# A change to a kernel

A Trainium2 kernel in raw Bass. Each change is traced through the code before it is run; then its result is given, and at the end why.

## The inputs

The reference program's inputs, by name, type and shape:

~~~text
L0_attn_x: float32 [8, 512, 128]
L0_attn_W_write: float32 [128, 128]
L0_attn_W_gate: float32 [1, 128]
L0_attn_W_out: float32 [128, 128]
L0_attn_W_beta: float32 [1, 128]
L0_attn_W_alpha: float32 [1, 128]
L0_attn_dt_bias: float32 [1]
L0_attn_A_log: float32 [1]
L0_ffn_Wqkv: float32 [6, 128, 3072]
L0_ffn_q_scale: float32 [6, 64]
L0_ffn_k_scale: float32 [6, 64]
L0_ffn_Wo: float32 [6, 1024, 128]
L0_ffn_ln_g: float32 [6, 128]
L0_ffn_ln_b: float32 [6, 128]
L0_ffn_W1: float32 [6, 128, 682]
L0_ffn_b1: float32 [6, 682]
L0_ffn_W2: float32 [6, 341, 128]
L0_ffn_b2: float32 [6, 128]
L1_attn_wq: float32 [128, 1, 128]
L1_attn_wk: float32 [128, 1, 128]
L1_attn_wv: float32 [128, 1, 128]
L1_attn_wo: float32 [1, 128, 128]
L1_ffn_Wg: float32 [128, 8]
L1_ffn_bg: float32 [8]
L1_ffn_W1: float32 [8, 128, 512]
L1_ffn_b1: float32 [8, 512]
L1_ffn_W2: float32 [8, 512, 128]
L1_ffn_b2: float32 [8, 128]
L2_attn_Wqk: float32 [128, 128]
L2_attn_bqk: float32 [128]
L2_attn_Wv: float32 [128, 128]
L2_attn_bv: float32 [128]
L2_attn_gamma: float32 [2, 128]
L2_attn_beta: float32 [2, 128]
L2_attn_rel_emb: float32 [32, 1]
L2_ffn_router_w: float32 [128, 8]
L2_ffn_router_b: float32 [8]
L2_ffn_W1: float32 [8, 128, 512]
L2_ffn_b1: float32 [8, 512]
L2_ffn_W2: float32 [8, 512, 128]
L2_ffn_b2: float32 [8, 128]
L3_attn_Wq: float32 [128, 128]
L3_attn_bq: float32 [128]
L3_attn_Wk: float32 [128, 128]
L3_attn_bk: float32 [128]
L3_attn_Wv: float32 [128, 128]
L3_attn_bv: float32 [128]
L3_attn_Wo: float32 [128, 128]
L3_attn_bo: float32 [128]
L3_ffn_Wg: float32 [8, 128]
L3_ffn_W1: float32 [8, 128, 512]
L3_ffn_b1: float32 [8, 512]
L3_ffn_W2: float32 [8, 512, 128]
L3_ffn_b2: float32 [8, 128]
~~~

## The kernel

This version passes the check below. Parts that the changes do not touch are left out, as marked.

~~~python
import math
import numpy as np
import concourse.bass as bass
from concourse import mybir
from contextlib import ExitStack
F32 = mybir.dt.float32
F32R = mybir.dt.float32r
BF16 = mybir.dt.bfloat16
I32 = mybir.dt.int32
ALU = mybir.AluOpType
ACT = mybir.ActivationFunctionType
AX = mybir.AxisListType.X
P = 128
SEQS = 8
TOKENS = 512
# ... lines 16 to 36 left out
class Normaliser:
    def __init__(self, nc, ph, g, banks, x_hat=None):
        self.nc, self.g, self.turned = nc, g, banks
# ... lines 40 to 44 left out
        self.wait_taken, self.stats_ready, self.aggregated, self.var_ready, self.rstd_ready, self.x_hat_ready, self.turned_ready, self.xh_ready = (
            ph.sem(f"ln_{n}") for n in ("wait_taken", "stats_ready", "aggregated", "var_ready", "rstd_ready", "x_hat_ready", "turned_ready", "xh_ready"))
# ... lines 47 to 51 left out
    def vector(self, dve):
        nc, g, at = self.nc, self.g, self.at
        with dve.Fori(1, SEQS // 2 + 1) as pair:
            def tile(i, t):
                return g.X[:, bass.ds(pair * 2 + (i - 2), 1), t * P:(t + 1) * P]
            for i in range(2):
                for t in range(TILES):
                    last = nc.vector.bn_stats(self.stats[:, i, t, :].unsqueeze(1), tile(i, t))
                last.then_inc(self.stats_ready, 1)
            for i in range(2):
                dve.wait_ge(self.stats_ready, at(pair, i))
# ... lines 63 to 65 left out
                last.then_inc(self.aggregated, 1)
                dve.wait_ge(self.aggregated, at(pair, i))
                nc.vector.tensor_scalar(self.var_eps[:, i], self.mean_var[:, i, :, 1], LN_EPS, None, ALU.add).then_inc(self.var_ready, 1)
# ... lines 69 to 77 left out
    def gpsimd(self, pool):
        nc, g, at = self.nc, self.g, self.at
        with pool.Fori(1, SEQS // 2 + 1) as pair:
            for i in range(2):
                pool.wait_ge(self.var_ready, at(pair, i))
# ... lines 83 to 95 left out
    def scalar(self, act):
        nc, g, at = self.nc, self.g, self.at
        act.sem_inc(self.xh_ready, 2)
        with act.Fori(1, SEQS // 2 + 1) as pair:
            for i in range(2):
                act.wait_ge(self.turned_ready, at(pair, i) + 2)
                act.sem_inc(self.wait_taken, 1)
                nc.scalar.copy(g.XH[:, bass.ds(pair * 2 + (i - 2), 1), :], self.turned[i][:].unsqueeze(1)).then_inc(self.xh_ready, 1)
        self.finished(act)
def moe_phase(nc, g, name, w, gelu, top2):
    E, FC = 8, 4
# ... lines 107 to 110 left out
    CHUNKS, AHEAD, BUFS = 4, 6, 8
    LOGITS, LISTS = 6, 7
    RANKS, TOTALS = 2, 3
    def body(ph):
        w1 = ph.sb("w1", [P, E, FC, P])
        wt_hi, wt_lo = (ph.sb(n, [P, 2, FC, P], F32R) for n in ("wt_hi", "wt_lo"))
        w2 = ph.sb("w2", [P, E, FC, P])
# ... lines 118 to 157 left out
        made = ph.sb("made", [P, BUFS, P])
        xt_hi, xt_lo = (ph.sb(n, [P, 2, P], F32R) for n in ("xt_hi", "xt_lo"))
        hid = ph.sb("hid", [P, 2, FC, P])
        back = [v[:].rearrange("p e b f -> p (e b) f") for v in (w1, w2)]
        bank = ph.ps("bank", [P, 8, 512])
        names = ["small_loaded", "w1_loaded", "w2_loaded", "b1_loaded", "router_turned", "router_ready", "stats_ready", "aggregated", "var_ready",
                 "rstd_ready", "shift_ready", "rows_ready", "rows_stored", "turned", "xh_ready", "wt_hi_ready", "wt_lo_ready",
# ... lines 165 to 183 left out
        def of(s):
            return slice(s * TILES, (s + 1) * TILES)
# ... lines 186 to 190 left out
        with nc.Block() as block:
            @block.sync
            def _(sp):
# ... lines 194 to 208 left out
                sp.dma_start(w2[:], w["w2"].rearrange("e (b f) d -> f e b d", f=P)).then_inc(q["w2_loaded"], 16)
# ... lines 210 to 212 left out
            def _(act):
                for s in range(SEQS):
                    act.wait_ge(q["shift_ready"], s + 1)
# ... lines 216 to 223 left out
                for c in range(CHUNKS):
                    part = slice(c * SPAN, (c + 1) * SPAN)
# ... lines 226 to 265 left out
            def _(pe):
# ... lines 267 to 277 left out
                def logits(s):
# ... lines 279 to 281 left out
                    for t in range(s * TILES, (s + 1) * TILES):
                        last = nc.tensor.matmul(bank[:, LOGITS, t * E:(t + 1) * E], g.XH[:, s, (t % TILES) * P:(t % TILES + 1) * P], wg[:], start=True, stop=True)
# ... lines 284 to 318 left out
                def down(j):
# ... lines 320 to 323 left out
                    for b in range(FC):
                        last = nc.tensor.matmul(bank[:, 6 + j % 2, 0:P], hid[:, j % 2, b, :], w2[:, bass.ds(e, 1), b, :], start=(b == 0), stop=(b == FC - 1))
# ... lines 326 to 335 left out
            def _(pool):
                for s in range(SEQS):
                    pool.wait_ge(q["var_ready"], s + 1)
                    nc.gpsimd.tensor_tensor(rstd[:, of(s)], var_eps[:, of(s)], g.minus_half[:, 0:TILES], ALU.pow).then_inc(q["rstd_ready"], 1)
                pool.wait_ge(q["small_loaded"], SMALL_LOADS)
                for c in range(CHUNKS):
                    part = slice(c * SPAN, (c + 1) * SPAN)
# ... lines 343 to 351 left out
                def send(j):
                    pool.wait_ge(q["y_ready"], j + 1)
                    nc.gpsimd.indirect_dma_start(g.y_rows, bass.IndirectOffsetOnAxis(ap=put[:, j:j + 1], axis=0),
                                                 made[:, j % BUFS, :], None).then_inc(sent[j % BUFS], 16)
# ... lines 356 to 363 left out
            def _(dve):
                def row_stats(s):
                    for t in range(s * TILES, (s + 1) * TILES):
                        last = nc.vector.bn_stats(stats[:, t, :], token(t))
                    last.then_inc(q["stats_ready"], 1)
                def row_variance(s):
                    dve.wait_ge(q["stats_ready"], s + 1)
                    for t in range(s * TILES, (s + 1) * TILES):
                        last = nc.vector.bn_aggr(mean_var[:, t, :], stats[:, t, :])
                    last.then_inc(q["aggregated"], 1)
                    dve.wait_ge(q["aggregated"], s + 1)
                    nc.vector.tensor_scalar(var_eps[:, of(s)], mean_var[:, of(s), 1], LN_EPS, None, ALU.add).then_inc(q["var_ready"], 1)
                def row_shift(s):
                    dve.wait_ge(q["rstd_ready"], s + 1)
                    nc.vector.scalar_tensor_tensor(shift[:, of(s)], mean_var[:, of(s), 0], -1.0, rstd[:, of(s)], ALU.mult, ALU.mult).then_inc(q["shift_ready"], 1)
                def copy_rows(s):
                    dve.wait_ge(q["turned"], s + 1)
                    nc.vector.tensor_copy(g.XH[:, s, :], bank[:, s % 2, :]).then_inc(q["xh_ready"], 1)
# ... lines 382 to 459 left out
                for c in range(CHUNKS):
                    part = slice(c * SPAN, (c + 1) * SPAN)
# ... lines 462 to 493 left out
                def finish(j, e):
# ... lines 495 to 497 left out
                    nc.vector.tensor_tensor(made[:, j % BUFS, :], bank[:, 6 + j % 2, 0:P], b2[:, bass.ds(e, 1), :].rearrange("p a d -> p (a d)"), ALU.add).then_inc(q["y_ready"], 1)
# ... lines 499 to 519 left out
def softmax_attention_phase(nc, g, name, w, causal_only):
    rope = causal_only
    Q_BANK, ROT_BANK, K_BANK, SCORE, TURNED, OUT = 0, 1, 2, (3, 4), 5, (6, 7)
    def body(ph):
# ... lines 524 to 555 left out
        bank = ph.ps("bank", [P, 8, TOKENS])
        names = ["loaded", "rot_ready", "stats_ready", "aggregated", "var_ready", "rstd_ready", "shift_ready", "x_hat_ready", "x_turned", "xs_ready",
# ... lines 558 to 565 left out
        def after(eng, key, count):
            if count > 0:
                eng.wait_ge(q[key], count)
        def nth(s, t):
            return s * TILES + t + 1
        def is_seq(s):
            return 0 <= s < SEQS
        with nc.Block() as block:
            @block.sync
            def _(sp):
                for dst, key in ((wq, "wq"), (wk, "wk"), (wv, "wv"), (wo, "wo"), (mask, "mask")):
                    sp.dma_start(dst[:], w[key]).then_inc(q["loaded"], 16)
# ... lines 578 to 580 left out
                else:
                    for i, key in enumerate(("bq", "bk", "bv")):
                        sp.dma_start(bias[:, i:i + 1], w[key].unsqueeze(1)).then_inc(q["loaded"], 16)
                    sp.dma_start(bo[:], w["bo"].partition_broadcast(P)).then_inc(q["loaded"], 16)
            @block.scalar
            def _(act):
# ... lines 587 to 601 left out
                def key(s):
# ... lines 603 to 616 left out
                def normalise(s):
                    act.wait_ge(q["shift_ready"], s + 1)
# ... lines 619 to 626 left out
                for s in range(-2, SEQS):
# ... lines 628 to 637 left out
                    if is_seq(s + 1) and not rope:
                        key(s + 1)
# ... lines 640 to 746 left out
            def _(pool):
# ... lines 748 to 751 left out
                for s in range(-2, SEQS):
                    if is_seq(s + 2):
                        pool.wait_ge(q["var_ready"], s + 3)
# ... lines 755 to 760 left out
            def _(dve):
# ... lines 762 to 782 left out
                def row_stats(s):
                    after(dve, "aggregated", s)
                    for t in range(TILES):
                        last = nc.vector.bn_stats(stats[:, t, :], g.X[:, s, t * P:(t + 1) * P])
                    last.then_inc(q["stats_ready"], 1)
                    dve.wait_ge(q["stats_ready"], s + 1)
                    for t in range(TILES):
                        last = nc.vector.bn_aggr(mean_var[:, t, :], stats[:, t, :])
                    last.then_inc(q["aggregated"], 1)
                    dve.wait_ge(q["aggregated"], s + 1)
                    after(dve, "rstd_ready", s)
                    nc.vector.tensor_scalar(var_eps[:], mean_var[:, :, 1], LN_EPS, None, ALU.add).then_inc(q["var_ready"], 1)
                def row_shift(s):
                    dve.wait_ge(q["rstd_ready"], s + 1)
                    after(dve, "x_hat_ready", s)
                    nc.vector.scalar_tensor_tensor(shift[:], mean_var[:, :, 0], -1.0, rstd[:], ALU.mult, ALU.mult).then_inc(q["shift_ready"], 1)
# ... lines 799 to 837 left out
def chunk_attention_phase(nc, g, name, w):
    PAIRS = SEQS // 2
    SPAN = 2 * P - 1
    def body(ph):
# ... lines 842 to 877 left out
        with nc.Block() as block:
# ... lines 879 to 892 left out
            def _(act):
# ... lines 894 to 897 left out
                with act.Fori(1, PAIRS + 1) as pair:
                    def at(i):
                        return (pair - 1) * 2 + (i + 1)
                    for i in range(2):
                        nc.scalar.copy(xs[:, i], g.XH[:, bass.ds(pair * 2 + (i - 2), 1), :].rearrange("p a t -> p (a t)")).then_inc(q["xs_ready"], 1)
# ... lines 903 to 997 left out
def local_transformer_phase(nc, g, name, w):
    LAYERS, HEADS, HD, BLOCK, WIN, BACK = 6, 16, 64, 32, 64, 32
    INNER = HEADS * HD
    CH = INNER // P
    HIDDEN = 341
    HCH = [(0, P), (P, P), (2 * P, HIDDEN - 2 * P)]
# ... lines 1004 to 1010 left out
    FFN_TURN, FFN_BACK, FFN_HIDDEN, FFN_OUT = (6, 7), 6, (6, 7, 3), 3
    def body(ph):
# ... lines 1013 to 1018 left out
        w2 = sb("w2", [P, 3, P])
        b1 = sb("b1", [P, 6])
        ln = sb("ln", [P, 3])
# ... lines 1022 to 1034 left out
        inv_norm = sb("inv_norm", [P, 2 * HEADS])
        q_t = sb("q_t", [P, CH, P])
        k_t = sb("k_t", [P, CH, BACK + TOKENS])
        scores = sb("scores", [P, CH, 2, WIN])
        top = sb("top", [P, 2, CH])
        probs_t = sb("probs_t", [P, CH, P])
        v_tile = sb("v_tile", [P, 2, CH, HD + 1])
        vals = sb("vals", [P, 2, BLOCKS, CH, HD + 1])
        inv_sum = sb("inv_sum", [P, 2, 2, 4])
        att = sb("att", [P, INNER])
        att_t = sb("att_t", [P, CH, P])
        y_tok = sb("y_tok", [P, TOKENS])
        stats = sb("stats", [P, TILES, 6])
        mean_var = sb("mean_var", [P, TILES, 2])
        var_eps = sb("var_eps", [P, TILES])
        rstd = sb("rstd", [P, TILES])
        shift = sb("shift", [P, TILES])
        y_hat = sb("y_hat", [P, TOKENS])
        xn = sb("xn", [P, TOKENS])
        gates = sb("gates", [P, 3, TOKENS])
        table_pick = sb("table_pick", [P, 3])
        bank = ph.ps("bank", [P, 8, TOKENS])
        per_tile = {"scores_done": 1, "v_projected": 1, "qk_projected": 2, "probs_turned": 1, "qk_turned": 2, "out_turned": 1, "pv_done": 2, "wo_done": 1,
                    "exp_done": 1, "v_copied": 1, "squared": 2, "probs_t_ready": 1, "qkt_copied": 2, "out_copied": 1,
# ... lines 1059 to 1067 stand in the diff
        vals_loaded = [ph.sem(f"vals_loaded{i}") for i in range(2)]
        split_hi, split_lo = ph.sem("split_hi"), ph.sem("split_lo")
        masks_ready, tables_ready, pads_ready = ph.sem("masks_ready"), ph.sem("tables_ready"), ph.sem("pads_ready")
        CONST_LOADS, FFN_LOADS = 16 * 4, 16 * 11
        PE_MADE = ("scores_done", "v_projected", "qk_projected", "probs_turned", "qk_turned", "out_turned", "pv_done", "wo_done",
                   "ffn_turned", "ffn_back", "gate_done", "a_done", "w2_done")
        ACT_MADE = ("exp_done", "v_copied", "squared", "probs_t_ready", "qkt_copied", "out_copied", "ys_hi_ready", "y_tok_ready", "y_hat_ready", "xn_ready", "gelu_done",
                    "logs_ready", "inv_norms_ready")
        DVE_MADE = ("max_ready", "centred", "products_ready", "norms_ready", "sums_inverted", "att_ready", "y_added",
                    "stats_ready", "aggregated", "var_ready", "shift_ready", "prod_ready", "seq_done")
        POOL_MADE = ("rotated", "norms_guarded", "qk_normed", "ys_ready", "rstd_ready")
        def credit(eng, made):
            for k in made:
                eng.sem_inc(q[k], per_tile[k] * TILES if k in per_tile else per_seq[k] * 2)
        def tile(key, m, k=None):
            c = per_tile[key]
            return (m + TILES) * c + (c if k is None else k)
        def seq(key, n, k=None):
            c = per_seq[key]
            return (n + 2) * c + (c if k is None else k)
        def vals_at(m, seen):
            own = sum(16 * 2 * BLOCKS for i in range(m % 2, m + 1, 2))
            return own + sum(16 * 2 for i in range(1 - m % 2, seen + 1, 2) if (i + 1) % TILES)
        def is_tile(m):
# ... lines 1092 to 1097 stand in the diff
            return buf[:, a * INNER:(a + 1) * INNER].rearrange("p (h d) -> p h d", d=HD)
        norm = Normaliser(nc, ph, g, [bank[:, 0, :], bank[:, 1, :]], rot[:].rearrange("p (i t) -> p i t", i=4)[:, 0:2])
        with nc.Block() as block:
            @block.sync
            def _(sp):
                sp.dma_start(base[:], w["rotary"]).then_inc(consts_loaded, 16)
                sp.dma_start(band[:], w["band"]).then_inc(consts_loaded, 16)
                for i, key in enumerate(("q_scale", "k_scale")):
                    sp.dma_start(scales[:, i].rearrange("p l d -> p (l d)"), w[key].rearrange("l d -> (l d)").partition_broadcast(P)).then_inc(consts_loaded, 16)
                def load_wqkv(layer):
                    sp.wait_ge(split_lo, 3 * layer)
                    sp.dma_start(stage[:], w["Wqkv"][layer]).then_inc(wqkv_loaded, 16)
                def load_wo(layer):
                    sp.wait_ge(q["wo_done"], tile("wo_done", layer * PER_LAYER - 1))
                    sp.dma_start(wo[:], w["Wo"][layer].rearrange("(c p) d -> p c d", p=P)).then_inc(wo_loaded, 16)
                def load_ffn(layer):
                    sp.wait_ge(q["seq_done"], seq("seq_done", layer * SEQS - 1))
                    sp.dma_start(w1[:], w["W1"][layer]).then_inc(ffn_loaded, 16)
                    sp.dma_start(w2[:, 0:2], w["W2"][layer, 0:2 * P].rearrange("(c p) d -> p c d", p=P)).then_inc(ffn_loaded, 16)
                    sp.dma_start(w2[0:HIDDEN - 2 * P, 2], w["W2"][layer, 2 * P:HIDDEN]).then_inc(ffn_loaded, 16)
                    for i, key in enumerate(("ln_g", "ln_b", "b2")):
                        sp.dma_start(ln[:, i:i + 1], w[key][layer].unsqueeze(1)).then_inc(ffn_loaded, 16)
                    for side in range(2):
                        at = side * HIDDEN
                        sp.dma_start(b1[:, 3 * side:3 * side + 2], w["b1"][layer, at:at + 2 * P].rearrange("(c p) -> p c", p=P),
                                     allow_slow_non_contiguous=True).then_inc(ffn_loaded, 16)
                        sp.dma_start(b1[0:HIDDEN - 2 * P, 3 * side + 2:3 * side + 3], w["b1"][layer, at + 2 * P:at + HIDDEN].unsqueeze(1)).then_inc(ffn_loaded, 16)
                    sp.nop().then_inc(ffn_loaded, 16)
# ... lines 1126 to 1140 left out
                load_wqkv(0)
                load_wo(0)
                load_ffn(0)
                for k in range(-2, ALL + 8):
                    layer, at = k // PER_LAYER, k % PER_LAYER
                    if 1 <= layer < LAYERS and at == 1:
                        load_wo(layer)
                    if is_tile(k + 1):
                        window_values(k + 1)
                    if layer + 1 < LAYERS and at == 0 and k >= 0:
                        load_wqkv(layer + 1)
                    if 1 <= layer < LAYERS and at == 6:
                        load_ffn(layer)
            @block.tensor
            def _(pe):
                norm.tensor(pe)
                credit(pe, PE_MADE)
                pe.wait_ge(pads_ready, 2)
                def product(out, hi, lo, d0, d1):
                    nc.tensor.matmul(out, hi, wqkv_hi[:, d0:d1], start=True, stop=False)
                    nc.tensor.matmul(out, hi, wqkv_lo[:, d0:d1], start=False, stop=False)
                    return nc.tensor.matmul(out, lo, wqkv_hi[:, d0:d1], start=False, stop=True)
                def ys_of(m):
                    cols = slice(m % TILES * P, (m % TILES + 1) * P)
# ... lines 1165 to 1174 stand in the diff
                    t = m % TILES
                    for odd in range(2):
                        nc.tensor.matmul(bank[:, SCORES[odd], :], ident16[:], band8[:, min(t, 1)].rearrange("p h k -> p (h k)"),
                                         start=True, stop=False, skip_group_check=True)
                    for c in range(CH):
                        for b in range(BLOCKS):
                            for odd in range(2):
                                rows = slice(HD * odd, HD * odd + HD)
                                c0 = t * P + b * BLOCK
                                last = nc.tensor.matmul(bank[b * BLOCK:(b + 1) * BLOCK, SCORES[odd], c * WIN:(c + 1) * WIN],
                                                        q_t[rows, c, b * BLOCK:(b + 1) * BLOCK], k_t[rows, c, c0:c0 + WIN],
                                                        start=False, stop=True, skip_group_check=True, tile_position=(HD * odd, b * BLOCK))
                    last.then_inc(q["scores_done"], 1)
                def project_v(m, k):
                    if m % TILES == 0:
                        pe.wait_ge(q["ys_ready"], seq("ys_ready", m // TILES))
                    if m % PER_LAYER == 0:
                        pe.wait_ge(split_lo, 3 * (m // PER_LAYER) + 3)
                    pe.wait_ge(q["y_added"], tile("y_added", k - 2))
                    pe.wait_ge(q["qkt_copied"], tile("qkt_copied", m - 1, 1))
                    ffn_banks_read(k - 1, (3,))
                    hi, lo = ys_of(m)
                    for i in range(2):
                        last = product(bank[:, VALUES[i], :], hi, lo, 2 * INNER + i * 512, 2 * INNER + (i + 1) * 512)
                    last.then_inc(q["v_projected"], 1)
                def project_qk(m, a, k):
                    if m % TILES == 0 and a == 0:
                        pe.wait_ge(q["ys_ready"], seq("ys_ready", m // TILES))
# ... lines 1203 to 1207 left out
                    else:
                        ffn_banks_read(k - 1, (6, 7))
                        if k % TILES == 3 and is_seq(k // TILES - 1):
                            pe.wait_ge(q["xn_ready"], seq("xn_ready", k // TILES - 1))
# ... lines 1212 to 1243 left out
                def weigh_values(m, i):
# ... lines 1245 to 1251 left out
                    for j in range(4):
                        for b in range(BLOCKS):
                            for odd in range(2):
                                rows, c = slice(HD * odd, HD * odd + HD), 4 * i + j
# ... lines 1256 to 1259 left out
                def project_out(m):
                    if m % PER_LAYER == 0:
                        pe.wait_ge(wo_loaded, 16 * (m // PER_LAYER + 1))
                    pe.wait_ge(q["out_copied"], tile("out_copied", m))
                    if is_tile(m + 2):
                        pe.wait_ge(q["qkt_copied"], tile("qkt_copied", m + 2, 1))
                    for c in range(CH):
                        last = nc.tensor.matmul(bank[:, WO_BANK, 0:P], wo[:, c, :], att_t[:, c, :], start=(c == 0), stop=(c == CH - 1))
                    last.then_inc(q["wo_done"], 1)
                def after_qk(k):
                    if is_tile(k + 2):
                        pe.wait_ge(q["products_ready"], tile("products_ready", k + 2))
                def ffn_turn(n, k):
                    after_qk(k)
                    pe.wait_ge(q["y_added"], tile("y_added", n * TILES + 3))
                    s = n % SEQS
                    for t in range(TILES):
                        for odd in range(2):
                            rows = slice(HD * odd, HD * odd + HD)
                            c0 = t * P + 1 - odd
                            last = nc.tensor.transpose(bank[:, FFN_TURN[odd], t * HD:(t + 1) * HD], g.XHP[rows, s, c0:c0 + P], g.ident[rows, rows])
                    last.then_inc(q["ffn_turned"], 1)
                def ffn_back(n, k):
                    after_qk(k - 1)
                    pe.wait_ge(q["y_hat_ready"], seq("y_hat_ready", n))
# ... lines 1285 to 1306 stand in the diff
                    if is_tile(k):
                        make_scores(k)
                    if t == 3 and is_seq(n - 1):
                        ffn_back(n - 1, k)
                    if is_tile(k + 1):
                        project_v(k + 1, k)
                    if is_tile(k + 2):
                        project_qk(k + 2, 0, k)
                    if is_tile(k - 1):
                        turn_out(k - 1, k)
                    if is_tile(k + 2):
                        project_qk(k + 2, 1, k)
                    if is_tile(k):
                        turn_probs(k)
                    if is_tile(k + 1):
                        turn_qk(k + 1, 0)
                        turn_qk(k + 1, 1)
                    if is_tile(k):
# ... lines 1325 to 1340 stand in the diff
                credit(act, ACT_MADE)
                def split_weights(layer, part):
                    cols = slice(part * INNER, (part + 1) * INNER)
                    act.wait_ge(wqkv_loaded, 16 * (layer + 1))
                    if part < 2:
                        act.wait_ge(q["qk_projected"], tile("qk_projected", layer * PER_LAYER - 1))
                    else:
                        act.wait_ge(q["v_projected"], tile("v_projected", layer * PER_LAYER - 1))
                    nc.scalar.copy(wqkv_hi[:, cols], stage[:, cols]).then_inc(split_hi, 1)
                def read_sequence(n):
                    s = n % SEQS
                    if n >= SEQS:
                        act.wait_ge(q["seq_done"], seq("seq_done", n - SEQS))
                    act.wait_ge(q["v_projected"], tile("v_projected", (n - 1) * TILES - 1))
                    nc.scalar.copy(ys_hi[0:HD, n % 2, :], g.XHP[0:HD, s, 1:])
                    nc.scalar.copy(ys_hi[HD:P, n % 2, :], g.XHP[HD:P, s, 0:TOKENS]).then_inc(q["ys_hi_ready"], 1)
                def exponentials(m):
                    act.wait_ge(q["centred"], tile("centred", m))
                    nc.scalar.activation(scores[:], scores[:], ACT.Exp).then_inc(q["exp_done"], 1)
                def copy_v(m):
                    act.wait_ge(q["v_projected"], tile("v_projected", m))
                    if m >= 1:
                        act.wait_ge(vals_loaded[(m - 1) % 2], vals_at(m - 1, m - 2))
                        act.wait_ge(vals_loaded[m % 2], vals_at(m - 2, m - 1))
# ... lines 1365 to 1389 left out
                def copy_turned(n):
                    act.wait_ge(q["ffn_turned"], seq("ffn_turned", n))
                    act.wait_ge(q["y_hat_ready"], seq("y_hat_ready", n - 1))
# ... lines 1393 to 1395 left out
                    last.then_inc(q["y_tok_ready"], 1)
                def ffn_normalise(n):
                    act.wait_ge(q["shift_ready"], seq("shift_ready", n))
                    act.wait_ge(q["ffn_back"], seq("ffn_back", n - 1))
                    for t in range(TILES):
                        cols = slice(t * P, (t + 1) * P)
                        last = nc.scalar.activation(y_hat[:, cols], y_tok[:, cols], ACT.Identity, bias=shift[:, t:t + 1], scale=rstd[:, t:t + 1])
                    last.then_inc(q["y_hat_ready"], 1)
                def scale_norm(n):
                    act.wait_ge(ffn_loaded, FFN_LOADS * (n // SEQS + 1))
                    act.wait_ge(q["ffn_back"], seq("ffn_back", n))
                    act.wait_ge(q["a_done"], seq("a_done", n - 1))
                    nc.scalar.activation(xn[:], bank[:, FFN_BACK, :], ACT.Identity, bias=ln[:, 1:2], scale=ln[:, 0:1]).then_inc(q["xn_ready"], 1)
                def gelus(n):
                    nc.scalar.activation(table_pick[:, 1:2], table_pick[:, 0:1], ACT.Gelu)
                    act.wait_ge(q["w2_done"], seq("w2_done", n - 1))
                    for i, (h0, hn) in enumerate(HCH):
                        act.wait_ge(q["gate_done"], seq("gate_done", n, i + 1))
                        nc.scalar.activation(gates[0:hn, i, :], bank[0:hn, FFN_HIDDEN[i], :], ACT.Gelu, bias=b1[0:hn, 3 + i:4 + i]).then_inc(q["gelu_done"], 1)
# ... lines 1415 to 1455 left out
            def _(pool):
# ... lines 1457 to 1461 left out
                def read_sequence(n):
                    s = n % SEQS
                    pool.wait_ge(q["ys_hi_ready"], seq("ys_hi_ready", n))
# ... lines 1465 to 1467 left out
                    pool.wait_ge(q["ys_ready"], seq("ys_ready", n))
                def rotate(m, a):
                    pool.wait_ge(q["products_ready"], tile("products_ready", m, a + 1))
                    pool.wait_ge(q["qk_turned"], tile("qk_turned", m - 1, a + 1))
                    for half in range(2):
                        to, of = slice(32 * half, 32 * half + 32), slice(32 - 32 * half, 64 - 32 * half)
# ... lines 1474 to 1483 left out
                def invert_deviation(n):
                    pool.wait_ge(q["var_ready"], seq("var_ready", n))
# ... lines 1486 to 1504 left out
            def _(dve):
# ... lines 1506 to 1511 left out
                def scale_tables(layer):
                    for a in range(2):
                        def scale_of(cols, width):
                            return scales[:, a, layer:layer + 1, cols].to_broadcast([P, TILES, width])
                        nc.vector.tensor_tensor(table[:, :, 2 * a, :], base[:, :, 2 * a, :], scale_of(slice(0, 64), 64), ALU.mult)
                        nc.vector.tensor_tensor(table[:, :, 2 * a + 1, 32:64], base[:, :, 2 * a + 1, 0:32], scale_of(slice(32, 64), 32), ALU.mult)
                        last = nc.vector.tensor_tensor(table[:, :, 2 * a + 1, 0:32], base[:, :, 2 * a + 1, 32:64], scale_of(slice(0, 32), 32), ALU.mult)
                    last.then_inc(tables_ready, 1)
                def split_weights(layer, part):
                    cols = slice(part * INNER, (part + 1) * INNER)
                    dve.wait_ge(split_hi, 3 * layer + part + 1)
                    nc.vector.tensor_tensor(wqkv_lo[:, cols], stage[:, cols], wqkv_hi[:, cols].bitcast(F32), ALU.subtract).then_inc(split_lo, 1)
# ... lines 1524 to 1540 left out
                def sum_squares(m, a):
                    cols = slice(a * HEADS, (a + 1) * HEADS)
                    dve.wait_ge(q["norms_guarded"], tile("norms_guarded", m - 1))
                    nc.vector.tensor_reduce(norm2[:, cols], of_heads(squares, a), AX, ALU.add).then_inc(q["norms_ready"], 1)
# ... lines 1545 to 1551 left out
                    nc.vector.tensor_tensor(att[:, i * 512:(i + 1) * 512].rearrange("p (c a d) -> p a c d", a=2, d=HD), weighed[:, :, :, 0:HD],
                                            inv_sum[:, i].unsqueeze(3).to_broadcast([P, 2, 4, HD]), ALU.mult).then_inc(q["att_ready"], 1)
                def add_output(m):
                    s, c0 = m // TILES % SEQS, m % TILES * P
                    dve.wait_ge(q["wo_done"], tile("wo_done", m))
                    y = g.XH[:, s, c0:c0 + P]
                    nc.vector.tensor_tensor(y, bank[:, WO_BANK, 0:P], y, ALU.add).then_inc(q["y_added"], 1)
                def ffn_stats(n):
                    dve.wait_ge(q["y_tok_ready"], seq("y_tok_ready", n))
                    for t in range(TILES):
                        last = nc.vector.bn_stats(stats[:, t, :], y_tok[:, t * P:(t + 1) * P])
                    last.then_inc(q["stats_ready"], 1)
                    dve.wait_ge(q["stats_ready"], seq("stats_ready", n))
                    for t in range(TILES):
                        last = nc.vector.bn_aggr(mean_var[:, t, :], stats[:, t, :])
                    last.then_inc(q["aggregated"], 1)
                    dve.wait_ge(q["aggregated"], seq("aggregated", n))
                    nc.vector.tensor_scalar(var_eps[:], mean_var[:, :, 1], LN_EPS, None, ALU.add).then_inc(q["var_ready"], 1)
                def ffn_shift(n):
                    dve.wait_ge(q["rstd_ready"], seq("rstd_ready", n))
                    nc.vector.scalar_tensor_tensor(shift[:], mean_var[:, :, 0], -1.0, rstd[:], ALU.mult, ALU.mult).then_inc(q["shift_ready"], 1)
                def ffn_products(n):
                    for i, (h0, hn) in enumerate(HCH):
                        dve.wait_ge(q["gelu_done"], seq("gelu_done", n, i + 1))
# ... lines 1576 to 1585 stand in the diff
                for k in range(-2, ALL + 8):
                    n, t = k // TILES, k % TILES
                    if is_tile(k):
                        centre(k)
                    if is_tile(k + 2):
                        products(k + 2, 0)
                        products(k + 2, 1)
                        sum_squares(k + 2, 0)
                    if t == 2 and is_seq(n - 1):
                        ffn_shift(n - 1)
                    if is_tile(k):
                        divide(k, 0)
                    if is_tile(k + 2):
                        sum_squares(k + 2, 1)
                    if is_tile(k - 1):
                        add_output(k - 1)
                    if is_tile(k):
# ... lines 1603 to 1610 stand in the diff
                        scale_tables((k + 3) // PER_LAYER)
                        split_weights((k + 3) // PER_LAYER, 0)
                        split_weights((k + 3) // PER_LAYER, 1)
                    if is_tile(k + 2) and (k + 2) % PER_LAYER == 0 and k > 0:
                        split_weights((k + 2) // PER_LAYER, 2)
    run_phase(nc, name, body)
def add_back_phase(nc, g, name):
    def body(ph):
        xs = ph.sb("xs", [P, 2, TOKENS])
        turned = [ph.ps(f"turned{i}", [P, TOKENS]) for i in range(2)]
        xs_ready, done, added = ph.sem("xs_ready"), ph.sem("turned_ready"), ph.sem("added")
        PAIRS = SEQS // 2
        with nc.Block() as block:
            @block.scalar
            def _(act):
                with act.Fori(1, PAIRS + 1) as pair:
                    for i in range(2):
                        act.wait_ge(done, (pair - 1) * 2 + (i + 1))
                        nc.scalar.copy(xs[:, i], g.XH[:, bass.ds(pair * 2 + (i - 2), 1), :].rearrange("p a t -> p (a t)")).then_inc(xs_ready, 1)
            @block.tensor
            def _(pe):
                pe.sem_inc(done, 2)
                with pe.Fori(1, PAIRS + 1) as pair:
                    for i in range(2):
# ... lines 1635 to 1648 left out
def delta_rule_phase(nc, g, name, w):
    PAIRS, LEVELS = SEQS // 2, 7
    def body(ph):
# ... lines 1652 to 1672 left out
        gates = ph.sb("gates", [P, 2, TILES, 2])
        carry = ph.sb("carry", [P, 2, TILES])
        bank = [[ph.ps(f"bank{i}{k}", [P, TOKENS]) for k in range(4)] for i in range(2)]
# ... lines 1676 to 1684 left out
        count.update(t1_done=LEVELS, t1_ready=LEVELS - 1, u_done=LEVELS - 2, ut_done=LEVELS - 1, inv_ready=LEVELS, inv_t_ready=LEVELS, off_ready=LEVELS,
                     vs_done=TILES, update_done=TILES, v_new_ready=TILES, state_ready=TILES + 1)
# ... lines 1687 to 1692 left out
        def credit(eng, made):
            for k in made:
# ... lines 1695 to 1699 left out
        def wait(eng, pair, key, i, k=1):
            if isinstance(q[key], list):
                eng.wait_ge(q[key][i], pair * count[key] + k)
            else:
                eng.wait_ge(q[key], pair * 2 + (i + 1))
        def done(ins, key, i):
            ins.then_inc(q[key][i] if isinstance(q[key], list) else q[key], 1)
# ... lines 1707 to 1716 left out
        cols = [slice(t * P, (t + 1) * P) for t in range(TILES)]
        norm = Normaliser(nc, ph, g, (bank[0][0], bank[1][0]), big["y"][:])
        with nc.Block() as block:
# ... lines 1720 to 1728 left out
            def _(pe):
# ... lines 1730 to 1736 left out
                with pe.Fori(1, PAIRS + 1) as pair:
                    def products(i, k, lhs, rhs, key):
                        for t in range(TILES):
                            last = nc.tensor.matmul(bank[i][k][:, cols[t]], lhs(t), rhs(t), start=True, stop=True)
                        done(last, key, i)
                    def turns(i, k, src, key):
                        for t in range(TILES):
                            last = nc.tensor.transpose(bank[i][k][:, cols[t]], src(t), g.ident[:])
                        done(last, key, i)
                    for i in range(2):
                        wait(pe, pair, "xs_ready", i)
                        wait(pe, pair - 1, "x_added", i)
                        turns(i, 0, lambda t: big["xs"][:, i, cols[t]], "x_turned")
                        for t in range(TILES):
                            last = nc.tensor.matmul(bank[i][1][:, 3 * t:3 * t + 3], big["xs"][:, i, cols[t]], wgates[:], start=True, stop=True)
                        done(last, "z_done", i)
                        products(i, 2, lambda t: big["xs"][:, i, cols[t]], lambda t: wwrite_t[:], "v_done")
                    for i in range(2):
                        wait(pe, pair, "rk_ready", i)
                        turns(i, 3, lambda t: big["rk"][:, i, cols[t]], "rk_turned")
# ... lines 1757 to 1765 left out
                    for i in range(2):
                        wait(pe, pair, "rkd_ready", i)
                        wait(pe, pair, "vb_ready", i)
                        turns(i, 2, lambda t: big["rkd"][:, i, cols[t]], "rkd_turned")
# ... lines 1770 to 1772 left out
                        turns(i, 1, lambda t: big["wkb"][:, i, cols[t]], "wkb_turned")
                    for i in range(2):
# ... lines 1775 to 1777 left out
                        products(i, 3, lambda t: keys_t[:, i, t * P:(t + 1) * P], lambda t: big["wkb_t"][:, i, cols[t]], "gram_done")
                    for level in range(LEVELS):
                        for i in range(2):
                            wait(pe, pair, "off_ready", i, level + 1)
                            if level == 0:
                                wait(pe, pair, "attn_ready", i)
                                wait(pe, pair, "m_ready", i)
                                products(i, 0, lambda t: off_t[:, i, 0, cols[t]], lambda t: g.ident[:], "t1_done")
                                continue
                            wait(pe, pair, "inv_ready", i, level)
                            products(i, 0, lambda t: off_t[:, i, level, cols[t]], lambda t: big["inv"][:, i, cols[t]], "t1_done")
                        if level == 0:
                            continue
                        for i in range(2):
                            wait(pe, pair, "t1_ready", i, level)
                            wait(pe, pair, "inv_t_ready", i, level)
                            if level < LEVELS - 1:
                                products(i, 1, lambda t: big["inv_t"][:, i, cols[t]], lambda t: big["t1"][:, i, cols[t]], "u_done")
                            if level == 1:
                                wait(pe, pair, "rkd_t_ready", i)
                            products(i, 2, lambda t: big["t1"][:, i, cols[t]], lambda t: big["inv_t"][:, i, cols[t]], "ut_done")
                    for i in range(2):
                        wait(pe, pair, "inv_t_ready", i, LEVELS)
                        products(i, 0, lambda t: big["inv_t"][:, i, cols[t]], lambda t: big["vb"][:, i, cols[t]], "vp_done")
                        wait(pe, pair, "wkbd_ready", i)
                        products(i, 1, lambda t: big["wkbd"][:, i, cols[t]], lambda t: big["inv_t"][:, i, cols[t]], "wkcd_done")
                    for t in range(TILES):
                        own = cols[t]
# ... lines 1806 to 1820 left out
                    for i in range(2):
                        wait(pe, pair, "o_ready", i)
                        products(i, 1, lambda t: big["o_t"][:, i, cols[t]], lambda t: wout_t[:], "out_done")
            @block.scalar
            def _(act):
# ... lines 1826 to 1832 left out
                with act.Fori(1, PAIRS + 1) as pair:
                    def copy(i, k, dst, key, done_key):
                        wait(act, pair, done_key, i)
                        done(nc.scalar.copy(dst, bank[i][k][:]), key, i)
                    for i in range(2):
                        wait(act, pair - 1, "out_done", i)
                        done(nc.scalar.copy(big["xs"][:, i], seq_of(g.XH, pair, i)), "xs_ready", i)
# ... lines 1840 to 1901 left out
            def _(dve):
# ... lines 1903 to 1907 left out
                with dve.Fori(1, PAIRS + 1) as pair:
# ... lines 1909 to 1915 left out
                    for i in range(2):
# ... lines 1917 to 1922 left out
                        done(nc.vector.reciprocal(gates[:, i], e_gates1[:, i]), "gates_ready", i)
# ... lines 1924 to 1931 left out
                    for i in range(2):
                        wait(dve, pair, "v_done", i)
                        wait(dve, pair, "gates_ready", i)
                        done(nc.vector.tensor_tensor(tiled(big["vb"], i), banked(i, 2), spread(gates[:, i, :, 1]), ALU.mult), "vb_ready", i)
                    for i in range(2):
# ... lines 1937 to 1939 left out
                        for t in range(TILES):
                            last = nc.vector.scalar_tensor_tensor(big["decayed"][:, i, cols[t]], bank[i][0][:, cols[t]], sm["dec"][:, i, t:t + 1], ceiling[:],
                                                                  ALU.subtract, ALU.min)
                        done(last, "floor_ready", i)
                    for i in range(2):
                        wait(dve, pair, "wk_ready", i)
                        done(nc.vector.tensor_tensor(tiled(big["wkb"], i), tiled(big["wk"], i), spread(gates[:, i, :, 1]), ALU.mult), "wkb_ready", i)
# ... lines 1947 to 1970 left out
                    for t in range(TILES):
                        for i in range(2):
# ... lines 1973 to 1975 left out
                            done(nc.vector.tensor_tensor(big["v_new"][:, i, cols[t]], big["vp"][:, i, cols[t]], bank[i][2][:, 0:P], ALU.subtract), "v_new_ready", i)
# ... lines 1977 to 1980 left out
                    for i in range(2):
                        wait(dve, pair, "out_done", i)
                        for t in range(TILES):
                            last = nc.vector.scalar_tensor_tensor(big["y"][:, i, cols[t]], bank[i][1][:, cols[t]], gates[:, i, t, 0:1], big["xt"][:, i, cols[t]], ALU.mult, ALU.add)
# ... lines 1985 to 1989 left out
class Kept:
    def __init__(self, nc, ctx):
# ... lines 1992 to 1994 left out
        self.XHP = sb("XH", [P, SEQS, 1 + TOKENS])
        self.XH = self.XHP[:, :, 1:]
# ... lines 1997 to 2029 left out
def build_program(nc, a, out):
    def of(layer, *names):
        return {n: a[f"{layer}_{n}"] for n in names}
    with ExitStack() as ctx:
# ... lines 2034 to 2045 left out
        moe_phase(nc, g, "moe1", {"wg": a["L1_ffn_Wg"], "wg_t": None, "bg": a["L1_ffn_bg"], "w1": a["L1_ffn_W1"], "b1": a["L1_ffn_b1"],
                                  "w2": a["L1_ffn_W2"], "b2": a["L1_ffn_b2"]} | lists, ACT.Gelu_apprx_tanh, top2=True)
        chunk_attention_phase(nc, g, "chunked", of("L2_attn", "Wqk", "bqk", "Wv", "bv", "gamma", "beta", "rel_emb")
                              | {n: a[n] for n in ("bucket", "chunk_mask")})
        moe_phase(nc, g, "moe2", {"wg": a["L2_ffn_router_w"], "wg_t": None, "bg": a["L2_ffn_router_b"], "w1": a["L2_ffn_W1"], "b1": a["L2_ffn_b1"],
                                  "w2": a["L2_ffn_W2"], "b2": a["L2_ffn_b2"]} | lists, ACT.Gelu, top2=False)
        softmax_attention_phase(nc, g, "relu", {n.lower(): ap for n, ap in of("L3_attn", "Wq", "Wk", "Wv", "Wo", "bq", "bk", "bv", "bo").items()}
                                | {"mask": a["less_later"]}, causal_only=False)
        moe_phase(nc, g, "moe3", {"wg": None, "wg_t": a["L3_ffn_Wg"], "bg": None, "w1": a["L3_ffn_W1"], "b1": a["L3_ffn_b1"],
                                  "w2": a["L3_ffn_W2"], "b2": a["L3_ffn_b2"]} | lists, ACT.Gelu, top2=False)
        store_phase(nc, g, out)
def shape_constants():
# ... lines 2058 to 2070 left out
    half = np.arange(0, 64, 2, dtype=f)
    angle = np.arange(TOKENS, dtype=f)[:, None] * (f(1) / f(10000) ** (half / f(64)))[None]
    scale = ((half + f(25.6)) / f(89.6))[None] ** ((np.arange(TOKENS, dtype=f) - f(256)) / f(16))[:, None]
# ... lines 2074 to 2106 left out
~~~

## The check

Each version is built for the chip and then run in the instruction-level simulator with its race detector on. The run must end, and the outputs must be finite and agree with the reference within bounds. A version can fail by a data race, a semaphore race, a deadlock, NaN or inf, wrong values, a read of memory that it has not written, or a refusal by the build. The simulator fills memory that was never written with NaN and refuses most reads of bytes that still belong to an earlier tile.

## Change 1, to the kernel above

~~~diff
--- before.py
+++ after.py
@@ -1059,9 +1059,9 @@
                     "max_ready": 1, "centred": 1, "qk_normed": 2, "products_ready": 2, "norms_ready": 2,
                     "sums_inverted": 2, "att_ready": 2, "y_added": 1,
                     "rotated": 2, "norms_guarded": 1, "logs_ready": 1, "inv_norms_ready": 1}
-        per_seq = {"ffn_turned": 1, "ffn_back": 1, "gate_done": 3, "a_done": 3, "w2_done": 1,
+        per_seq = {"ffn_turned": 1, "ffn_back": 1, "gate_done": 3, "a_done": 3, "w2_done": 2,
                    "ys_hi_ready": 1, "y_tok_ready": 1, "xn_ready": 1, "gelu_done": 3,
-                   "stats_ready": 1, "aggregated": 1, "var_ready": 1, "y_hat_ready": 1, "shift_ready": 1, "prod_ready": 3, "seq_done": 1,
+                   "stats_ready": 1, "aggregated": 1, "var_ready": 1, "y_hat_ready": 1, "shift_ready": 1, "prod_ready": 3, "seq_done": 2,
                    "ys_ready": 1, "rstd_ready": 1}
         q = {k: ph.sem(k) for k in (*per_tile, *per_seq)}
         consts_loaded, wqkv_loaded, wo_loaded, ffn_loaded = (ph.sem(k) for k in ("consts_loaded", "wqkv_loaded", "wo_loaded", "ffn_loaded"))
@@ -1092,6 +1092,10 @@
             return 0 <= m < ALL
         def is_seq(n):
             return 0 <= n < RUNS
+        def out_halves(n, t):
+            if n % SEQS == SEQS - 1:
+                return {1: (0, 1)}.get(t, ())
+            return {1: (0,), 2: (1,)}.get(t, ())
         def two(banks):
             return bank[:, banks[0]:banks[1] + 1, :].rearrange("p a n -> p (a n)")
         def of_heads(buf, a):
@@ -1165,10 +1169,12 @@
                     return [y[:, m // TILES % 2, cols] for y in (ys_hi, ys_lo)]
                 def ffn_banks_read(k, banks):
                     n, t = k // TILES, k % TILES
-                    for key, m, parts in {0: [("prod_ready", n - 2, (6, 7, 3))], 1: [("y_tok_ready", n - 1, (6, 7)), ("seq_done", n - 2, (3,))],
+                    for key, m, parts in {0: [("prod_ready", n - 2, (6, 7, 3))], 1: [("y_tok_ready", n - 1, (6, 7))],
                                           2: [("y_tok_ready", n - 1, (6, 7))], 3: [("gelu_done", n - 1, (6, 7, 3))]}[t]:
                         if is_seq(m) and set(parts) & set(banks):
                             pe.wait_ge(q[key], seq(key, m))
+                    if is_seq(n - 2) and out_halves(n - 2, t) and 3 in banks:
+                        pe.wait_ge(q["seq_done"], seq("seq_done", n - 2, out_halves(n - 2, t)[-1] + 1))
                 def make_scores(m):
                     pe.wait_ge(q["qkt_copied"], tile("qkt_copied", m))
                     pe.wait_ge(q["att_ready"], tile("att_ready", m - 1, 1))
@@ -1285,22 +1291,28 @@
                     for t in range(TILES):
                         last = nc.tensor.transpose(bank[:, FFN_BACK, t * P:(t + 1) * P], y_hat[:, t * P:(t + 1) * P], g.ident[:])
                     last.then_inc(q["ffn_back"], 1)
-                def ffn_gate(n, k):
-                    pe.wait_ge(q["xn_ready"], seq("xn_ready", n))
-                    pe.wait_ge(ffn_loaded, FFN_LOADS * (n // SEQS + 1))
-                    after_qk(k)
-                    pe.wait_ge(q["seq_done"], seq("seq_done", n - 1))
-                    for i, (h0, hn) in enumerate(HCH):
+                def ffn_gate(n, k, chunks):
+                    if 0 in chunks:
+                        pe.wait_ge(q["xn_ready"], seq("xn_ready", n))
+                        pe.wait_ge(ffn_loaded, FFN_LOADS * (n // SEQS + 1))
+                        after_qk(k)
+                    else:
+                        pe.wait_ge(q["seq_done"], seq("seq_done", n - 1))
+                    for i in chunks:
+                        h0, hn = HCH[i]
                         nc.tensor.matmul(bank[0:hn, FFN_HIDDEN[i], :], w1[:, HIDDEN + h0:HIDDEN + h0 + hn], xn[:], start=True, stop=True).then_inc(q["gate_done"], 1)
-                def ffn_a(n, k):
-                    after_qk(k)
-                    for i, (h0, hn) in enumerate(HCH):
+                def ffn_a(n, k, chunks):
+                    if 0 in chunks:
+                        after_qk(k)
+                    for i in chunks:
+                        h0, hn = HCH[i]
                         pe.wait_ge(q["gelu_done"], seq("gelu_done", n, i + 1))
                         nc.tensor.matmul(bank[0:hn, FFN_HIDDEN[i], :], w1[:, h0:h0 + hn], xn[:], start=True, stop=True).then_inc(q["a_done"], 1)
-                def ffn_out(n, k):
+                def ffn_out(n, half):
                     pe.wait_ge(q["prod_ready"], seq("prod_ready", n))
+                    cols = slice(half * 256, half * 256 + 256)
                     for i, (h0, hn) in enumerate(HCH):
-                        last = nc.tensor.matmul(bank[:, FFN_OUT, :], w2[0:hn, i, :], gates[0:hn, i, :], start=(i == 0), stop=(i == 2))
+                        last = nc.tensor.matmul(bank[:, FFN_OUT, cols], w2[0:hn, i, :], gates[0:hn, i, cols], start=(i == 0), stop=(i == 2))
                     last.then_inc(q["w2_done"], 1)
                 for k in range(-2, ALL + 8):
                     n, t = k // TILES, k % TILES
@@ -1325,16 +1337,21 @@
                         weigh_values(k, 0)
                     if is_tile(k - 1):
                         project_out(k - 1)
+                    if t == 0 and is_seq(n - 2):
+                        ffn_a(n - 2, k, (0,))
+                    if t == 3 and is_seq(n - 1):
+                        ffn_gate(n - 1, k, (0,))
                     if is_tile(k):
                         weigh_values(k, 1)
                     if t == 0 and is_seq(n - 2):
-                        ffn_a(n - 2, k)
-                    if t == 1 and is_seq(n - 2):
-                        ffn_out(n - 2, k)
+                        ffn_a(n - 2, k, (1, 2))
+                    if is_seq(n - 2):
+                        for half in out_halves(n - 2, t):
+                            ffn_out(n - 2, half)
                     if t == 1 and is_seq(n - 1):
                         ffn_turn(n - 1, k)
                     if t == 3 and is_seq(n - 1):
-                        ffn_gate(n - 1, k)
+                        ffn_gate(n - 1, k, (1, 2))
             @block.scalar
             def _(act):
                 norm.scalar(act)
@@ -1576,10 +1593,10 @@
                         dve.wait_ge(q["a_done"], seq("a_done", n, i + 1))
                         nc.vector.scalar_tensor_tensor(gates[0:hn, i, :], bank[0:hn, FFN_HIDDEN[i], :], b1[0:hn, i:i + 1], gates[0:hn, i, :],
                                                        ALU.add, ALU.mult).then_inc(q["prod_ready"], 1)
-                def ffn_add(n):
-                    s = n % SEQS
-                    dve.wait_ge(q["w2_done"], seq("w2_done", n))
-                    nc.vector.scalar_tensor_tensor(g.XH[:, s, :], bank[:, FFN_OUT, :], ln[:, 2:3], g.XH[:, s, :], ALU.add, ALU.add).then_inc(q["seq_done"], 1)
+                def ffn_add(n, half, made):
+                    s, cols = n % SEQS, slice(half * 256, half * 256 + 256)
+                    dve.wait_ge(q["w2_done"], seq("w2_done", n, made + 1))
+                    nc.vector.scalar_tensor_tensor(g.XH[:, s, cols], bank[:, FFN_OUT, cols], ln[:, 2:3], g.XH[:, s, cols], ALU.add, ALU.add).then_inc(q["seq_done"], 1)
                 scale_tables(0)
                 for part in range(3):
                     split_weights(0, part)
@@ -1603,8 +1620,9 @@
                         divide(k, 1)
                     if t == 0 and is_seq(n - 2):
                         ffn_products(n - 2)
-                    if t == 1 and is_seq(n - 2):
-                        ffn_add(n - 2)
+                    if is_seq(n - 2):
+                        for half in out_halves(n - 2, t):
+                            ffn_add(n - 2, half, out_halves(n - 2, t)[-1])
                     if t == 1 and is_seq(n - 1):
                         ffn_stats(n - 1)
                     if is_tile(k + 3) and (k + 3) % PER_LAYER == 0 and k > 0:
~~~

### Trace

1. Hunks, in order.
- Counts: `w2_done` and `seq_done` go from 1 to 2 per sequence.
- New `out_halves(n, t)`: both halves at t=1 for n%8==7, otherwise half 0 at t=1 and half 1 at t=2.
- `ffn_banks_read`: the `seq_done` entry becomes a separate wait that follows `out_halves`, for bank 3.
- `ffn_gate` and `ffn_a` take `chunks`. The `seq_done` wait moves to the call without chunk 0.
- `ffn_out` writes 256 columns of bank 3 per half.
- PE loop: chunk 0 of a (bank 6) and of gate (bank 6) go before `weigh_values(k, 1)`; chunks 1 and 2 (banks 7, 3) stay after it. `ffn_out` runs at t=1 and t=2.
- DVE: `ffn_add` works by half and waits for `w2_done` at `made + 1`.
- DVE loop: calls follow `out_halves`.

2. Counts. `credit` adds `per_seq[k] * 2`, so both semaphores start at 4. `seq("seq_done", n)` is (n+2)*2+2. For n=0 that is 6, reached after two adds. `seq("seq_done", 0, 1)` is 5, after the first. `seq("w2_done", n-1)` in `gelus` still means both halves, so `gates` is not overwritten while half 1 is unread. Full-sequence waits in `read_sequence` and `load_ffn` also scale. The order of halves is always 0 then 1 on both engines, so each value has one meaning.

3. Last sequence of a layer, n=7: at k=37 (t=1, n-2=7) PE issues both halves. DVE waits `seq("w2_done", 7, 2)` for both adds, so PE is finished with bank 3 before DVE reads it. `load_ffn(1)` is queued at k=38 and waits for `seq_done` of 7 in full. `w2` and `ln` are thus free, and the adds that read `ln[:, 2:3]` are done.

4. Do the halves damage each other's PSUM state? `start=True` for half 1 clears the written-bits of the whole bank. The Trainium skill's PSUM page says only bits are cleared, not data. Half 0's three-matmul group has ended, and nothing accumulates onto it afterwards. The split is numerically sound; the contraction sum per column is unchanged.

5. Middle trip, n-2=0. k=9: half 0 enters bank 3, DVE add makes `seq_done` 5. k=10: `project_v(11, 10)` calls `ffn_banks_read(9, (3,))`; n=2, t=1, `out_halves(0,1)` is (0,), so it waits for 5 before writing V. At the end of k=10 half 1 goes out. k=11: `ffn_banks_read(10, (3,))` waits for 6. So the wait inside `project_v` separates half 0's DVE read from every PE write to bank 3 in the next iteration. The guard of V's own readers before an `ffn_out` is in lines left out, and is not judged here. Does t=2 need something different there? The same sequence of tile steps precedes the out as at t=1.

6. Could chunk 0 of a, now before `weigh_values(k, 1)`, deadlock? It waits for `gelu_done`. At t=0, `project_v` has already called `ffn_banks_read(k-1, ...)` with t=3, which waits for all of `gelu_done` of that sequence. The wait is met before the moved place. For gate chunk 0, `project_qk` has at k%4==3 the wait `xn_ready` of k//4-1, again earlier in the iteration. Banks 6 and 7 are released by `after_qk(k)`, which the chunk-0 call keeps, and chunks 1 and 2 follow it in program order.

7. Gate without the `seq_done` wait for chunk 0: it writes bank 6, not bank 3. Chunks 1 and 2 wait for `seq_done` of n-1 in full before bank 3 is written. That closes.

8. Tail. `project_v(k + 1, k)` runs only under `is_tile(k + 1)`, with ALL=192, so last at k=190. The outs continue to k=197. Sequence 46: 46%8 is 6, so it has separate halves.
- k=192 (t=0): `ffn_a(46)`, DVE products make `prod_ready` of 46 complete.
- k=193 (t=1): PE does `ffn_out(46, 0)`, increments `w2_done`, then `ffn_turn(47)`. This waits for `y_added` of tile 191, made at DVE's k=192; `after_qk` is empty as 195 is no tile. DVE's `ffn_add(46, 0, 0)` waits for the first half only and reads bank 3, columns 0 to 255.
- k=194 (t=2): every tile step is off (193 to 196 are no tiles). PE goes to `ffn_out(46, 1)`, which waits only for `prod_ready` of 46, already met for half 0. It writes bank 3, columns 256 to 511.

9. Is anything between them ordering DVE's read of half 0 before PE's write of half 1? PE's waits from `ffn_out(46, 0)` to `ffn_out(46, 1)` are `y_added` of tile 191 and `prod_ready` of 46. Both increments precede `ffn_add(46, 0, 0)` on DVE, so neither implies it. The `seq_done` wait that covers this in the steady state sits in `project_v`, which does not run. The transposes of `ffn_turn` give only a delay, not an order.

10. Are disjoint columns enough? The PSUM page says collision is by bank and quadrant, whatever the columns, for a TensorE write against a VectorE read. Both cover all 128 partitions of bank 3, so this is an unordered bank conflict. Before the change, the next bank-3 write after `ffn_out(46)` was the gate of 47 at k=195, behind `seq_done` of 46. The split puts a new write ahead of that wait.

11. Remaining: sequence 47 at k=197 emits both halves and DVE waits for 2; clean. For n-2=45, half 0 at k=189 and half 1 at k=190: `project_v(191, 190)` runs and waits. Half 1 of 45 is followed at k=195 by the gate of 47 (whose `seq_done` wait covers 46, hence 45) and at k=191 by `ffn_gate(46)`, which waits for 45. At k=192 a-chunk 2 is also behind that. Only sequence 46 is exposed.

12. Weighing: counts, numerics and progress hold. The one fault is at k=193/194: PE's half 1 write to bank 3 is unordered with DVE's half 0 add. The bytes are disjoint, so it depends on the detector judging PSUM by bank, as the check's rule on bank conflicts suggests. The forecast is a data race, a PSUM bank conflict in the drain of the loop.

Verdict before the run: it fails with a data race (chance of passing: 17 in 100).

### Result

The version failed with a data race.

~~~text
PsumBankConflict: PSUM bank conflict (core 0): DVE READ(local_bank) and the earlier PE WRITE(local_bank) both use PSUM bank 3, partitions 0-31, and nothing orders them: the earlier instruction is PE instruction #38434 and engine DVE is only synchronized with PE instructions through #38423.
Prior Instruction I-46121 :  PE Matmult out=[dt.float32@local_bank_set+1792:[[4096, 128], [1, 256]]] in=[dt.float32@local_gates_set+1280:[[1536, 85], [1, 256]], dt.float32@local_w2_set+256:[[384, 85], [1, 128]]] start_tensor_calc=False stop_tensor_calc=True tile_size=(128, 128) tile_position=(0, 0)  update:S[local_w2_done]++1
Current Instruction I-63384 : DVE TensorScalarPtr wait:S[local_w2_done]>=97 out=[dt.float32@XH_set+3079:[[4104, 128], [1, 256]]] in=[dt.float32@local_bank_set+1536:[[4096, 128], [1, 256]], dt.float32@local_ln_set+2:[[3, 128], [1, 1]], dt.float32@XH_set+3079:[[4104, 128], [1, 256]]] op0=AluOpType.add reverse0=False op1=AluOpType.add reverse1=False apply_transpose=False is_tensor_scalar_addr=False is_scalar_tensor_tensor=True is_tensor_tensor_scan=False negate_second_output=False  update:S[local_seq_done]++1
~~~

## Trying a fix

Step 9 found this fault. The DVE wait for `local_w2_done` at 97 is (46+2)*2+1, so it is `ffn_add(46, 0, 0)`. PE #38434 writes bank 3 from offset 3*512+256, which is `ffn_out(46, 1)`. That call lacks a wait for half 0's `seq_done`.

~~~diff
--- before.py
+++ after.py
@@ -1348,4 +1348,6 @@
                     if is_seq(n - 2):
                         for half in out_halves(n - 2, t):
+                            if t == 2:
+                                pe.wait_ge(q["seq_done"], seq("seq_done", n - 2, 1))
                             ffn_out(n - 2, half)
                     if t == 1 and is_seq(n - 1):
~~~

At t=2 only half 1 goes out, so for sequence 46 PE now waits for `seq_done` at 97, which `ffn_add(46, 0, 0)` makes from a `w2_done` already sent. That add never needs half 1, so no cycle arises. Sequences with n%8==7 skip the wait, and the others met it in `project_v`. The later gate of 47 waits for 98. A second fault in left-out drain lines is the remaining risk. Chance of passing: 92 in 100.

The patched version passed the check.

The run confirms that the race of `ffn_add(46, 0, 0)` with half 1 is gone and that the drain completes; the patched version was not run on a chip. The patch cures the fault. Half 1 of sequence 46 can no longer overlap half 0's add; other split sequences already had this order from `project_v`. The change otherwise stays, and the printed lines show no other place to mend.

## Why change 1 failed

The rule, from the Trainium skill's PSUM page, is that PE and DVE must be ordered by bank and quadrant, even on disjoint columns. That page says an overlapping pair on trn2 raises `PSUM_COLLISION` and readers mostly get wrong data, so a chip is exposed. Before the change, one matmul group filled the whole bank, and the next PE write there, the gate of 47, waited for `seq_done` of 46.

The trace in hindsight. The forecast was right, and steps 8 to 10 decided it. Step 6 is too broad: at k=191 `project_qk(193, ...)` does not run, so no earlier `xn_ready` wait of that iteration stands before gate chunk 0 of 46, which now precedes `weigh_values(191, 1)`. At k=192 `project_v` does not run either, but there `weigh_values` is off too, so nothing is reordered. The patched version keeps both placements and passed. Step 12's condition on the detector judging PSUM by bank is settled by the message, but the printed check states no "rule on bank conflicts" as that step says. Step 5 rests on left-out lines for the readers of V and for the banks in `VALUES`. Step 11's claim that only sequence 46 is exposed holds on the printed lines: half 1 of 45 at k=190 comes after `project_v(191, 190)`, whose `ffn_banks_read(189, (3,))` waits for half 0's add. The trace named no second fault, and the run after the patch showed none.

To carry over. When a write to one PSUM bank is split into parts and another engine reads a part before the last one is written, check for a wait between that read and the next part's write to the same bank and quadrants, also in the loop's drain, where guarded steps that carried the wait no longer run.
